# A change to a kernel

A Trainium2 kernel in raw Bass for eight cores. Each change is traced through the code before it is run; then its result is given, and at the end why.

## The inputs

From the reference program:

~~~python
kernel_name = 'mk_prb_d1_jaxref_2048_850e49'
def setup_inputs(seed: int = 0):
    np.random.seed(seed)
    _w = jnp.asarray
    def _L0_attn_setup():
        import jax, jax.numpy as jnp
        import numpy as np
        EMBED_DIM = 2048
        NUM_HEADS = 16
        HEAD_DIM = EMBED_DIM // NUM_HEADS
        KV_C = 512
        Q_C = 1536
        B, S = (2, 2048)
        SCALE = 1.0 / np.sqrt(HEAD_DIM)
        key = jax.random.key(seed)
        ks = jax.random.split(key, 6)
        init = lambda k, shape: jax.random.normal(k, shape, dtype=jnp.float32) / np.sqrt(shape[1])
        return {'x': jax.random.normal(ks[0], (B, S, EMBED_DIM), dtype=jnp.float32), 'w_dq': init(ks[1], (Q_C, EMBED_DIM)), 'w_uq': init(ks[2], (NUM_HEADS * HEAD_DIM, Q_C)), 'w_dkv': init(ks[3], (KV_C, EMBED_DIM)), 'w_ukv': init(ks[4], (2 * NUM_HEADS * HEAD_DIM, KV_C)), 'w_out': init(ks[5], (EMBED_DIM, EMBED_DIM))}
    _L0_attn_in = _L0_attn_setup()
    def _L0_ffn_setup():
        import jax, jax.numpy as jnp
        import numpy as np
        EPS = 1e-05
        def _weight_quant(w):
            scale = jnp.clip(jnp.mean(jnp.abs(w)), EPS, None)
            wq = jnp.clip(jnp.round(w / scale), -1.0, 1.0) * scale
            return w + jax.lax.stop_gradient(wq - w)
        def _act_quant(x):
            scale = 127.0 / jnp.clip(jnp.max(jnp.abs(x), axis=-1, keepdims=True), EPS, None)
            xq = jnp.clip(jnp.round(x * scale), -128.0, 127.0) / scale
            return x + jax.lax.stop_gradient(xq - x)
        def _bitlinear(x, w):
            return jnp.einsum('...i,oi->...o', _act_quant(x), _weight_quant(w))
        key = jax.random.key(seed)
        k1, k2, k3, k4 = jax.random.split(key, 4)
        d_model, d_ffn = (2048, 8192)
        B, S = (4, 2048)
        x = jax.random.normal(k1, (B, S, d_model), dtype=jnp.float32)
        w_gate = jax.random.normal(k2, (d_ffn, d_model), dtype=jnp.float32) * d_model ** (-0.5)
        w_up = jax.random.normal(k3, (d_ffn, d_model), dtype=jnp.float32) * d_model ** (-0.5)
        w_down = jax.random.normal(k4, (d_model, d_ffn), dtype=jnp.float32) * d_ffn ** (-0.5)
        return {'x': x, 'w_gate': w_gate, 'w_up': w_up, 'w_down': w_down}
    _L0_ffn_in = _L0_ffn_setup()
    _d = {
        "L0_attn_x": _L0_attn_in["x"],
        "L0_attn_w_dq": _L0_attn_in["w_dq"],
        "L0_attn_w_uq": _L0_attn_in["w_uq"],
        "L0_attn_w_dkv": _L0_attn_in["w_dkv"],
        "L0_attn_w_ukv": _L0_attn_in["w_ukv"],
        "L0_attn_w_out": _L0_attn_in["w_out"],
        "L0_ffn_w_gate": _L0_ffn_in["w_gate"],
        "L0_ffn_w_up": _L0_ffn_in["w_up"],
        "L0_ffn_w_down": _L0_ffn_in["w_down"],
    }
    _x0 = _d["L0_attn_x"]
    _d["L0_attn_x"] = jax.random.normal(jax.random.fold_in(jax.random.key(seed), 1), (2, 4096, 2048), dtype=_x0.dtype)
    del _x0
    return _d
~~~

## The kernel

This version passes the check below. Parts that the changes do not touch are left out, as marked.

~~~python
import math
import contextlib
import numpy as np
import ml_dtypes
import concourse.bass as bass
import concourse.mybir as mybir
from concourse.bass_utils import run_bass_kernel_spmd
F32 = mybir.dt.float32
BF16 = mybir.dt.bfloat16
F16 = mybir.dt.float16
I32 = mybir.dt.int32
I16 = mybir.dt.int16
AF = mybir.ActivationFunctionType
ALU = mybir.AluOpType
AX = mybir.AxisListType.X
NCORES = 8
D = 2048
FD = 16
QCD = 12
KVCD = 4
HN = 16
FF = 8192
FH = FF // 128
NK = 4608
NKC = 36
NQ = 1024
NQT = 8
SCALE = 1.0 / math.sqrt(128.0)
F16B = 1536.0
EPS = 1e-5
# ... lines 31 to 34 left out
NW = float(D) * FF
TILES = [0, 4, 1, 5, 2, 6, 3, 7] + list(range(8, NKC))
def items_of(h):
    fl = [f for j in range(9) for f in (("k", h + 1, j), ("v", h + 1, j))] if h + 1 < HN else []
    return fl[:3] + [("o", h - 1, 0)] + fl[3:] if h >= 1 else fl
FIRST_ITEMS = [f for j in range(9) for f in (("k", 0, j), ("v", 0, j))]
ALL_ITEMS = FIRST_ITEMS + [f for h in range(HN) for f in items_of(h)] + [("o", HN - 1, 0)]
# ... lines 42 to 48 stand in the diff
V_AFTER = (1, 2, 4, 5, 7, 8, 10, 11, 13, 14, 16, 17)
S_AFTER = (3, 9, 15, 22, 29)
XR = 6
H_SLOT = [(p + 2) % 4 if p < 22 else p % 2 for p in range(FH // 2 - 2)]
H_USE = [1 + H_SLOT[:p].count(s) for p, s in enumerate(H_SLOT)]
H_PREV = [max([q for q in range(p) if H_SLOT[q] == s], default=None) for p, s in enumerate(H_SLOT)]
def h_place(n):
    return (n + 4) % FH
def build_nc():
# ... lines 58 to 61 left out
    wdkv_d = nc.dram_tensor("wdkvt", [KVCD, 128, D], F32, kind="ExternalInput").ap()
    wukv_d = nc.dram_tensor("wukvT", [512, 2 * D], F32, kind="ExternalInput").ap()
    wo_d = nc.dram_tensor("wot", [FD, 128, D], F32, kind="ExternalInput").ap()
    wg_d = nc.dram_tensor("wgt", [FH, 128, D], F32, kind="ExternalInput").ap()
    wu_d = nc.dram_tensor("wut", [FH, 128, D], F32, kind="ExternalInput").ap()
    wd_d = nc.dram_tensor("wdt", [FH, 128, D], F32, kind="ExternalInput").ap()
    xot_d = nc.dram_tensor("xot", [FD, 128, NQ], F32, kind="ExternalInput").ap()
    masks_d = nc.dram_tensor("masks", [128, 128], BF16, kind="ExternalInput").ap()
    ident_d = nc.dram_tensor("identc", [128, 128], BF16, kind="ExternalInput").ap()
    cid_d = nc.dram_tensor("cidc", [1, 8], I32, kind="ExternalInput").ap()
# ... lines 72 to 78 stand in the diff
    masksb = at("masksb", [128, 128], BF16, 206)
    qcur = at("qcur", [128, 2, NQ], BF16, 0.5)
    small = {}
    off = 4.5 * KB
    for name, shape, dt in (
            ("mv", [128, NKC, 2], F32), ("lnv", [128, NKC], F32), ("rstd", [128, NKC], F32),
            ("nbias", [128, NKC], F32), ("bst", [128, 2, 4, 6], F32), ("scq", [128, 8], F32),
            ("xnmax", [128, 8], F32), ("acc3", [128, 4], F32), ("thr", [128, 16], F32),
            ("sgs", [128, 8], F32),
            ("hlow", [128, 8], F32), ("vec", [128, 4, 8], F32), ("identf", [128, 128], F32), ("auxs", [128, 16], F32),
# ... lines 89 to 94 left out
    scq, xnmax, acc3, thr = small["scq"], small["xnmax"], small["acc3"], small["thr"]
    sgs, hlow = small["sgs"], small["hlow"]
    vec, identf, auxs, cpool = small["vec"], small["identf"], small["auxs"], small["cpool"]
    onesf, cids, rcp = small["onesf"], small["cids"], small["rcp"]
# ... lines 99 to 103 left out
    otall = at("otall", [128, HN, NQ], BF16, 76)
    xrs = tuple(at("xr%d" % i, [128, D], F32, kb) for i, kb in enumerate((44, 52, 60, 68, 152, 196)))
    xnf = at("xnf", [128, 2, FD, 512], BF16, 76)
    xnofm = at("xnofm", [128, FD, NQ], BF16, 108)
    xntb = at("xntb", [128, 3, D], BF16, 140)
    qcfm = at("qcfm", [128, QCD, NQ], BF16, 140)
    wdkv = at("wdkv", [128, KVCD, FD, 128], BF16, 164)
    wring = at("wring", [128, 4, D], BF16, 180)
    xo = at("xo", [128, 2, D], F32, 60)
    sfa, sfb = at("sfa", [128, D], F32, 180), at("sfb", [128, D], F32, 188)
# ... lines 114 to 141 stand in the diff
    qrow = at("qrow", [128, NQ], F32, 136)
    hqs = (at("hqa", [128, 34, NQ], BF16, 8), at("hqb", [128, 16, NQ], BF16, 76), at("hqc", [128, 14, NQ], BF16, 108))
    hqi = (at("hqai", [128, 34, NQ], I16, 8), at("hqbi", [128, 16, NQ], I16, 76), at("hqci", [128, 14, NQ], I16, 108))
    dgd = at("dgd", [128, 8, 128], F32, 128)
    aob = at("aob", [128, 2, NQ], BF16, 132)
    td1 = at("td1", [128, 2, 4, 4, 128], BF16, 158)
    td1i = at("td1i", [128, 2, D], I16, 158)
    dst = at("dst", [128, 2, D], F32, 166)
# ... lines 150 to 153 left out
    accTw = at("accTw", [128, 3, 128], F32, 206.25)
    pp = tuple(nc.alloc_psum_tensor("pp%d" % i, [128, 1024], F32) for i in range(4))
    banks = tuple(pp[i // 2][:, 512 * (i % 2):512 * (i % 2) + 512] for i in range(8))
# ... lines 157 to 159 left out
    def sem(name):
        return stack.enter_context(nc.semaphore(name))
# ... lines 162 to 166 left out
    tp_mm, tp_v, dkv_mm, dkv_s = sem("tp_mm"), sem("tp_v"), sem("dkv_mm"), sem("dkv_s")
    xo_ld, xqn_s, xqm_v, xq_sc, xqr_s, xq_v = ((sem("xo_ld0"), sem("xo_ld1")), sem("xqn_s"), sem("xqm_v"),
                                               sem("xq_sc"), sem("xqr_s"), sem("xq_v"))
    xt_mm, xt_v, xqs_o = sem("xt_mm"), sem("xt_v"), (sem("xqs_o0"), sem("xqs_o1"))
    qp_mm, qp_ev = sem("qp_mm"), sem("qp_ev")
    f_in, p_f = (sem("f_in0"), sem("f_in1")), sem("p_f")
    p_in, p_u = tuple(sem("p_in%d" % i) for i in range(4)), sem("p_u")
    v_in, p_v = tuple(sem("v_in%d" % i) for i in range(V_RING)), sem("p_v")
    s_in, p_s = tuple(sem("s_in%d" % i) for i in range(S_RING)), sem("p_s")
    pg_in, p_g, sd_v, sd_t = (sem("pg_in0"), sem("pg_in1")), sem("p_g"), sem("sd_v"), sem("sd_t")
    kv_mm, kv_ev = sem("kv_mm"), sem("kv_ev")
    sc_mm, ex_s, pv_mm = sem("sc_mm"), sem("ex_s"), sem("pv_mm")
    rc_v, nr_v, vo_v, t0_v, qw_v, qc_v = sem("rc_v"), sem("nr_v"), sem("vo_v"), sem("t0_v"), sem("qw_v"), sem("qc_v")
    op_mm, ao_v, ao_o = sem("op_mm"), sem("ao_v"), (sem("ao_o0"), sem("ao_o1"))
    wo_in = tuple(sem("wo_in%d" % i) for i in range(6))
    xqf_in, sc_v, sc_t, sg_v, sg_mm, sg_row = (sem("xqf_in"), sem("sc_v"), sem("sc_t"), sem("sg_v"),
# ... lines 183 to 190 stand in the diff
    hq_v, hq_s = sem("hq_v"), sem("hq_s")
    d_in, dt_s, dq_v = (sem("d_in0"), sem("d_in1")), sem("dt_s"), sem("dq_v")
    d1_mm, d2_mm, ym_v, yx_v, y_v = sem("d1_mm"), sem("d2_mm"), sem("ym_v"), sem("yx_v"), sem("y_v")
    xo_in, ao_in = (sem("xo_in0"), sem("xo_in1")), (sem("ao_in0"), sem("ao_in1"))
    y_o, y_l = tuple(sem("y_o%d" % i) for i in range(4)), sem("y_l")
    scale_blocks = [w[k] for w in (wg_d, wu_d, wd_d) for k in range(FH)]
    def acc_col(k, half=0):
        return accTw[:, k // 64, 2 * (k % 64) + half:2 * (k % 64) + half + 1]
    def heads_out(bank_no):
        return pp[bank_no // 2].ap()[:, 512 * (bank_no % 2):512 * (bank_no % 2) + 387].rearrange(
            "p (b c) -> p b c", c=129)
    sums_out = (heads_out(0), heads_out(2)[:, 0:2, :], heads_out(1))
    onrm_out = (onrm[:, 0:3, :], onrm.ap().rearrange("p (a b) c -> p a b c", b=4)[:, :, 3, :], onrm[:, 4:7, :])
    def hq(n):
# ... lines 205 to 210 stand in the diff
        return hqi[part][:, n - first, :]
    def sync_prog(e):
        e.dma_start(out=identb[:], in_=ident_d).then_inc(c_id, 16)
        for it in range(XR):
# ... lines 215 to 226 left out
        for k in range(NU):
            e.wait_ge(qp_mm, 2 * (QCD + 2 * k))
            if k >= 4:
                e.wait_ge(p_u, k - 3)
            e.dma_start(out=sring[:, k % 4, :], in_=scale_blocks[NF + k]).then_inc(p_in[k % 4], 16)
        e.wait_ge(p_u, NU)
        for b in range(NV):
# ... lines 234 to 244 stand in the diff
            elif n >= 4:
                e.wait_ge(gt_s, n - 3)
            e.dma_start(out=gst[:, n % 2, :], in_=wg_d[n]).then_inc(gw_in[n % 2], 16)
            if n in (2, 3):
                e.wait_ge(t0_v, 2 * n - 2)
            elif n >= 4:
                e.wait_ge(ut_s, n - 3)
            e.dma_start(out=ust[:, n % 2, :], in_=wu_d[n]).then_inc(uw_in[n % 2], 16)
        def load_h(p):
            if p == 0:
                e.wait_ge(hs_o[0], 16 * 15)
                e.wait_ge(hs_o[1], 16 * 15)
# ... lines 257 to 263 stand in the diff
                e.wait_ge(hq_v, 2 * H_PREV[p] + 6)
            e.dma_start(out=hpair[H_SLOT[p]].ap().rearrange("p a c -> p (a c)"), in_=hs_d[p]
# ... lines 266 to 272 stand in the diff
        for p in range(9):
            load_h(p)
        load_wd(0)
# ... lines 276 to 282 left out
        def load_y(oc):
            if oc == 0:
                e.wait_ge(d1_mm, 16)
                e.wait_ge(hq_v, FH)
# ... lines 287 to 300 left out
        for oc in range(4, FD):
# ... lines 302 to 309 left out
    def pool_prog(e):
# ... lines 311 to 321 left out
        for n in range(4, QCD + FD):
# ... lines 323 to 332 left out
            if n in (5, 8, 14, 17):
                cc = (5, 8, 14, 17).index(n)
                if cc == 2:
                    e.wait_ge(xqn_s, NQT)
                e.dma_start(out=wukv[:, cc, :], in_=wukv_d[cc * 128:(cc + 1) * 128, :]).then_inc(wu_c, 16)
        e.wait_ge(qp_mm, 2 * (QCD + FD))
        for b in range(NS):
            if b >= S_RING:
# ... lines 341 to 363 stand in the diff
            if oc + 6 < FD:
                e.dma_start(out=wob[:, oc % 6, :, :].rearrange("p f c -> p (f c)"), in_=wo_d[oc + 6]
                            ).then_inc(wo_in[oc % 6], 16)
        for oc in range(FD - 1):
            e.wait_ge(y_v, oc + 1)
            e.dma_start(out=y_d[oc * 128:(oc + 1) * 128, :], in_=hst[:, oc % 4, :]).then_inc(y_o[oc % 4], 16)
        e.wait_ge(y_v, FD)
        e.dma_start(out=y_d[128 * (FD - 1):128 * FD, 0:512], in_=hst[:, 3, 0:512]).then_inc(y_o[3], 16)
# ... lines 372 to 374 left out
    def act_prog(e):
        def dkv_evac(d):
            gi, cc = divmod(d, KVCD)
            e.wait_ge(dkv_mm, d + 1)
            e.activation(out=ckv[:, cc, gi * 512:(gi + 1) * 512], in_=banks[cc], func=AF.Identity).then_inc(dkv_s, 1)
        def abs_full(k, buf, ready, n, done):
            e.wait_ge(ready, n)
            e.activation(out=buf, in_=buf, func=AF.Abs, accum_out=acc_col(k)).then_inc(done, 1)
# ... lines 383 to 417 left out
        def abs_half(i):
# ... lines 419 to 421 left out
            e.activation(out=buf, in_=buf, func=AF.Abs, accum_out=acc_col(S_FIRST + b, half)).then_inc(p_s, 1)
        pk = 0
        for h in range(HN):
            for t in range(NKC):
# ... lines 426 to 430 left out
                e.activation(out=ptile[:, n % 4, q0:512], in_=banks[3 + n % 3][:, q0:512], func=AF.Exp, scale=SCALE,
                             bias=EXPB).then_inc(ex_s, 1)
                if t in S_AFTER and pk < 2 * NS:
                    abs_half(pk)
# ... lines 435 to 457 stand in the diff
            e.activation(out=hq(n), in_=hqint(n), func=AF.Identity).then_inc(hq_s, 1)
        def tern_wd(m, out):
            e.wait_ge(d_in[m % 2], 16 * (m // 2 + 1))
            e.wait_ge(sd_v, 4)
            e.activation(out=out, in_=dst[:, m % 2, :], func=AF.Identity, scale=thr[:, 2:3]).then_inc(dt_s, 1)
# ... lines 463 to 478 left out
    def dve_prog(e):
# ... lines 480 to 551 left out
        def abs_half(i):
            b, half = divmod(i, 2)
            e.wait_ge(v_in[b % V_RING], 16 * (b // V_RING + 1))
            e.reduce_sum(out=acc_col(V_FIRST + b, half), in_=svr[:, b % V_RING, 1024 * half:1024 * half + 1024],
                         axis=AX, apply_absolute_value=True).then_inc(p_v, 1)
# ... lines 557 to 581 left out
        def normalise(h):
            e.wait_ge(pv_mm, NKC * (h + 1))
            if h >= 1:
                e.wait_ge(kv_mm, ITEM_NO["o", h - 1, 0])
                e.wait_ge(nr_v, 3 * h)
# ... lines 587 to 589 left out
            for g in range(3):
                e.wait_ge(rc_v, 3 * h + g + 1)
                e.tensor_tensor(out=onrm_out[g], in0=sums_out[g][:, :, 0:128],
                                in1=cols[g].unsqueeze(2).to_broadcast([128, 2 if g == 1 else 3, 128]), op=ALU.mult
                                ).then_inc(nr_v, 1)
        def tern_first(n, gu):
            e.wait_ge((gw_in, uw_in)[gu][n], 16)
            e.tensor_scalar(out=twi[:, n, gu, :], in0=(gst, ust)[gu][:, n, :], scalar1=thr[:, gu:gu + 1],
                            scalar2=None, op0=ALU.mult).then_inc(t0_v, 1)
# ... lines 599 to 604 stand in the diff
            e.wait_ge(p_v, 2 * NV)
            e.wait_ge(p_s, 2 * NS)
            for mi in range(2):
                e.reduce_sum(out=acc3[:, mi:mi + 1], in_=accTw[:, mi, :], axis=AX).then_inc(sc_v, 1)
            e.wait_ge(sc_t, 1)
            e.tensor_copy(out=auxs[0:1, 4:6], in_=banks[7][0:1, 0:2]).then_inc(sc_v, 1)
        def weight_rows():
            e.wait_ge(sc_t, 2)
            e.tensor_scalar(out=auxs[:, 8:10], in0=banks[7][:, 0:2], scalar1=1.0 / NW, scalar2=EPS,
                            op0=ALU.mult, op1=ALU.max).then_inc(sc_v, 1)
            e.wait_ge(sc_v, 4)
            e.reciprocal(out=thr[:, 0:2], in_=auxs[:, 8:10]).then_inc(sc_v, 1)
# ... lines 617 to 641 left out
        for h in range(HN):
            if h >= 1:
                normalise(h - 1)
            for i, f in enumerate(items_of(h)):
                item_evac(f, 6 + ITEM_NO[f] % 2)
                if i == 4:
                    q_copy(h + 1)
                if i in V_AFTER and pk < 2 * NV:
                    abs_half(pk)
# ... lines 651 to 700 stand in the diff
            if s >= 4:
                e.wait_ge(hb_in[H_SLOT[p]], 16 * H_USE[p])
            src = hst[:, s, :] if s < 4 else hpair[H_SLOT[p]][:, half, :]
            if s == 34:
                e.wait_ge(op_mm, 2 * FD)
# ... lines 706 to 708 left out
            e.tensor_tensor(out=hqint(n), in0=src, in1=qrow[:], op=ALU.mult).then_inc(hq_v, 1)
        def clip_wd(m, out, src):
            e.wait_ge(dt_s, m + 1)
            e.tensor_scalar(out=out, in0=src, scalar1=-1.0, scalar2=1.0, op0=ALU.max, op1=ALU.min).then_inc(dq_v, 1)
        def clip1(b):
            clip_wd(b, td1[:, b % 2, :, :, :].rearrange("p f o c -> p (f o c)"), td1i[:, b % 2, :])
# ... lines 715 to 726 stand in the diff
        e.tensor_scalar(out=vec[:, 1, :], in0=vec[:, 0, :], scalar1=1.0 / 127.0, scalar2=None, op0=ALU.mult
# ... lines 728 to 734 stand in the diff
        e.scalar_tensor_tensor(out=thr[:, 7:8], in0=auxs[:, 10:11], scalar=1.0 / (127.0 * 127.0),
                               in1=auxs[:, 9:10], op0=ALU.mult, op1=ALU.mult).then_inc(sd_v, 1)
        e.wait_ge(sd_v, 5)
        e.wait_ge(hx_v, 4)
        e.reciprocal(out=vec[:, 2, :], in_=vec[:, 1, :]).then_inc(hx_v, 1)
        e.tensor_scalar(out=vec[:, 3, :], in0=vec[:, 3, :], scalar1=thr[:, 7:8], scalar2=None, op0=ALU.mult
                        ).then_inc(hx_v, 1)
        e.wait_ge(hx_v, 6)
        for t in range(8):
            e.tensor_scalar(out=dgh[:, t, :], in0=identf[:], scalar1=vec[:, 2, t:t + 1], scalar2=None,
                            op0=ALU.mult).then_inc(dg_v, 1)
# ... lines 746 to 755 stand in the diff
                ao_evac(oc)
            if oc == 0:
                for s in range(4):
# ... lines 759 to 798 left out
        for oc in range(4):
# ... lines 800 to 812 left out
        for oc in range(4, FD):
# ... lines 814 to 821 left out
    def pe_prog(e):
        e.wait_ge(c_id, 16)
        for i in range(NKC + 4):
            if i < NKC:
                e.wait_ge(xn_s, i + 1)
                for half in range(2):
                    if i >= 2:
                        e.wait_ge(tp_v, 2 * (i - 2) + half + 1)
                    for f in range(8):
                        fc = 8 * half + f
                        mm = e.transpose(out=tbanks[2 * (i % 2) + half][:, f * 128:(f + 1) * 128],
                                         in_=xntb[:, i % 3, fc * 128:(fc + 1) * 128], identity=identb[:])
                    mm.then_inc(tp_mm, 1)
            if i >= 4:
# ... lines 836 to 840 left out
                for fc in range(FD):
# ... lines 842 to 844 left out
                    mm = e.matmul(out=banks[cc], lhsT=wdkv[:, cc, fc, :], rhs=rhs,
# ... lines 846 to 848 left out
        def own_transpose(it):
            e.wait_ge(xq_v, it + 1)
            for half in range(2):
                if it >= 2:
                    e.wait_ge(xt_v, 2 * (it - 2) + half + 1)
                for f in range(8):
                    fc = 8 * half + f
                    mm = e.transpose(out=tbanks[2 * (it % 2) + half][:, f * 128:(f + 1) * 128],
# ... lines 857 to 859 left out
        for n in range(QCD + FD):
# ... lines 861 to 864 left out
            for half in range(2):
# ... lines 866 to 869 left out
                for fc in range(nch):
                    mm = e.matmul(out=banks[i % 4], lhsT=wring[:, n % 4, fc * 128:(fc + 1) * 128],
# ... lines 872 to 888 left out
        def fill_mm(f, bank_no, lo, hi):
            kind, i, j = f
            if kind == "o":
                if lo == 0:
                    e.wait_ge(nr_v, 3 * (i + 1))
                out = obank if bank_no == 3 else tbanks[bank_no - 4]
                for u in range(2 * lo, 2 * hi):
                    mm = e.transpose(out=out[:, 128 * u:128 * u + 128], in_=onrm[:, u, :], identity=identb[:])
            else:
                bank = banks[bank_no]
                for u in range(lo, hi):
                    if kind == "k":
                        mm = e.matmul(out=bank, lhsT=wukv[:, u, i * 128:(i + 1) * 128],
                                      rhs=ckv[:, u, j * 512:(j + 1) * 512], start=(u == 0), stop=(u == 3))
                    else:
                        for cc in range(KVCD):
                            mm = e.matmul(out=bank[:, 128 * u:128 * u + 128],
                                          lhsT=ckv[:, cc, (4 * j + u) * 128:(4 * j + u + 1) * 128],
                                          rhs=wukv[:, cc, D + i * 128:D + (i + 1) * 128],
                                          start=(cc == 0), stop=(cc == 3))
            if hi == 4:
                mm.then_inc(kv_mm, 1)
# ... lines 911 to 948 left out
        def weigh(n):
# ... lines 950 to 958 left out
            for b in range(key % 4 if key < 8 else 0, 4):
                mm = e.matmul(out=out_block(key, b), lhsT=ptile[:, n % 4, 128 * b:128 * b + 128],
# ... lines 961 to 984 left out
        for h in range(HN):
            items = items_of(h)
            for t in range(NKC):
# ... lines 988 to 995 left out
                for i, lo, hi in todo:
                    f = items[i]
                    if lo == 0:
                        e.wait_ge(kv_ev, ITEM_NO[f] - 2)
                    fill_mm(f, 6 + ITEM_NO[f] % 2, lo, hi)
# ... lines 1001 to 1054 stand in the diff
        for b in range(16):
            e.wait_ge(dq_v, b + 1)
            for hc in range(4 * b, 4 * b + 4):
                e.wait_ge(hq_s, h_place(hc) + 1)
                for o in range(4):
                    for half in range(2):
                        mm = e.matmul(out=banks[2 * o + half], lhsT=td1[:, b % 2, hc % 4, o, :],
                                      rhs=hq(hc)[:, half * 512:(half + 1) * 512], start=(hc == 0), stop=(hc == FH - 1))
            mm.then_inc(d1_mm, 1)
        for oc in range(4, FD - 1):
            e.wait_ge(ym_v, oc - 3)
            for q in range(4):
                m = 16 + 4 * (oc - 4) + q
                e.wait_ge(dq_v, m + 1)
                for hc in range(16 * q, 16 * q + 16):
                    for half in range(2):
                        mm = e.matmul(out=banks[2 * (oc % 4) + half], lhsT=td2[:, (m - 16) % 6, hc % 16, :],
# ... lines 1072 to 1074 left out
        for half in range(2):
            for hc in range(FH):
# ... lines 1077 to 1079 left out
                mm = e.matmul(out=banks[6 + half], lhsT=td2[:, (m - 16) % 6, hc % 16, :],
# ... lines 1081 to 1128 left out
        (b0, i0), (b1, i1) = halves_of(c)
# ... lines 1130 to 1142 left out
        (b0, i0), (b1, i1) = halves_of(c)
# ... lines 1144 to 1146 left out
~~~

## The check

Each version is built for the chip and then run in the instruction-level simulator with its race detector on. The run must end, and the outputs must be finite and agree with the reference within bounds. A version can fail by a data race, a semaphore race, a deadlock, NaN or inf, wrong values, a read of memory that it has not written, or a refusal by the build. The simulator fills memory that was never written with NaN and refuses most reads of bytes that still belong to an earlier tile.

## Change 1, to the kernel above

~~~diff
--- before.py
+++ after.py
@@ -42,7 +42,7 @@
 ITEM_NO = {f: i + 1 for i, f in enumerate(ALL_ITEMS)}
 NITEM = len(ALL_ITEMS)
 LAST_FILL = ITEM_NO["v", HN - 1, 8]
-NF, NU, NV, NS = 4, 8, 83, 35
+NF, NU, NV, NS = 4, 8, 87, 35
 NG = 3 * FH - NF - NU - NV - NS
 V_FIRST, S_FIRST, G_FIRST = NF + NU, NF + NU + NV, NF + NU + NV + NS
 V_RING, S_RING = 4, 2
@@ -72,7 +72,7 @@
     y_d = nc.dram_tensor("y", [D, NQ], F32, kind="ExternalOutput").ap()
     hs_d = nc.dram_tensor("hs", [FH // 2, 128, 2 * NQ], F32).ap()
     aos_d = nc.dram_tensor("aos", [FD, 128, NQ], BF16).ap()
-    xqs_d = nc.dram_tensor("xqs", [NQT, 128, D], BF16).ap()
+    xqs_d = nc.dram_tensor("xqs", [NQT, 128, D], F16).ap()
     def at(name, shape, dt, kb):
         return nc.alloc_sbuf_tensor_at(name, shape, dt, offset=SB0 + int(kb * KB))
     identb = at("identb", [128, 128], BF16, 0)
@@ -114,28 +114,32 @@
     xnq = at("xnq", [128, D], F32, 92)
     xqi = at("xqi", [128, D], I16, 100)
     xqt = at("xqt", [128, D], BF16, 104)
-    xqf = at("xqf", [128, 2, FD, 128], BF16, 196)
+    xqf = at("xqf", [128, 2, FD, 128], F16, 196)
     sring = at("sring", [128, 4, D], F32, 108)
     svr = at("svr", [128, V_RING, D], F32, 108)
     ssr = at("ssr", [128, S_RING, D], F32, 158)
-    sgb = at("sgb", [128, 2, D], F32, 124)
+    sgb = at("sgb", [128, 2, D], F32, 182)
     kg = at("kg", [128, 2, NK], BF16, 140)
     vg = at("vg", [128, 2, NKC, 130], BF16, 175.5)
     ptile = at("ptile", [128, 4, 512], BF16, 194)
     onrm = at("onrm", [128, 8, 128], BF16, 198)
     qdyn = at("qdyn", [128, 2, 3, 512], BF16, 200)
-    xqfm = at("xqfm", [128, NQT, FD, 128], BF16, 8)
+    xqfm = at("xqfm", [128, NQT, FD, 128], F16, 108)
+    tsum = at("tsum", [128, 3, 4, 8, 128], F16, 8)
     gst = at("gst", [128, 2, D], F32, 40)
     ust = at("ust", [128, 2, D], F32, 56)
     sgrow = at("sgrow", [128, NQ], F32, 72)
-    gs = at("gs", [128, 2, NQ], F32, 108)
-    hmx = at("hmx", [128, NQ], F32, 116)
-    hmn = at("hmn", [128, NQ], F32, 120)
+    gs = at("gs", [128, 2, NQ], F32, 198)
+    hmx = at("hmx", [128, NQ], F32, 32)
+    p1s = at("p1s", [128, 2, 512], F32, 36)
+    p7s = at("p7s", [128, 512], F32, 0.5)
+    qsn = at("qsn", [128, 512], F32, 156)
     dgh = at("dgh", [128, 8, 128], F32, 124)
-    dga = at("dga", [128, 8, 128], F32, 108)
+    dga = at("dga", [128, 8, 128], F32, 32)
     wob = at("wob", [128, 6, FD, 128], BF16, 182)
-    tw = at("tw", [128, 3, 2, FD, 128], BF16, 158)
-    twi = at("twi", [128, 3, 2, FD * 128], I16, 158)
+    tw = at("tw", [128, 2, 2, FD, 128], F16, 158)
+    twi = at("twi", [128, 2, 2, FD * 128], I16, 158)
+    ws = at("ws", [128, 4, 8, 128], F16, 174)
     hst = at("hst", [128, 4, NQ], F32, 140)
     hpair = tuple(at("hpair%d" % i, [128, 2, NQ], F32, kb) for i, kb in enumerate((140, 148, 108, 116)))
     drow = at("drow", [128, NQ], F32, 0.5)
@@ -183,8 +187,11 @@
                                                sem("sg_mm"), sem("sg_row"))
     gw_in, uw_in = (sem("gw_in0"), sem("gw_in1")), (sem("uw_in0"), sem("uw_in1"))
     gt_s, ut_s, tg_v, tu_v = sem("gt_s"), sem("ut_s"), sem("tg_v"), sem("tu_v")
-    g_mm, u_mm, gs_v, si_s, h_v, hm_v = (sem("g_mm"), sem("u_mm"), sem("gs_v"), sem("si_s"),
-                                         sem("h_v"), sem("hm_v"))
+    m1, m2, m3, m4, m5, m6, m7 = tuple(sem("m%d" % i) for i in range(1, 8))
+    ws1_v, ws2_v, ws3_v, ws4_v, ts_v = sem("ws1_v"), sem("ws2_v"), sem("ws3_v"), sem("ws4_v"), sem("ts_v")
+    s1_s, s7_s, sq_s, c11_v, c21_v, c22_v = (sem("s1_s"), sem("s7_s"), sem("sq_s"), sem("c11_v"),
+                                             sem("c21_v"), sem("c22_v"))
+    gs_v, si_s, h_v, ha_s, hm_v = sem("gs_v"), sem("si_s"), sem("h_v"), sem("ha_s"), sem("hm_v")
     hs_o = (sem("hs_o0"), sem("hs_o1"))
     hb_in = tuple(sem("hb_in%d" % i) for i in range(4))
     hx_t, hx_v, dg_v, row_mm, row_v = sem("hx_t"), sem("hx_v"), sem("dg_v"), sem("row_mm"), sem("row_v")
@@ -205,6 +212,12 @@
         n = h_place(n)
         part, first = (0, 0) if n < 34 else (1, 34) if n < 50 else (2, 50)
         return hqs[part][:, n - first, :]
+    def gate_w(n, k):
+        return tw[:, n % 2, 0, 8 * k:8 * k + 8, :]
+    def up_w(n, k):
+        return tw[:, n % 2, 1, 8 * k:8 * k + 8, :]
+    def own(half, k):
+        return xqfm[:, 4 * half:4 * half + 4, 8 * k:8 * k + 8, :]
     def hqint(n):
         n = h_place(n)
         part, first = (0, 0) if n < 34 else (1, 34) if n < 50 else (2, 50)
@@ -234,11 +247,12 @@
             if b >= V_RING:
                 e.wait_ge(p_v, 2 * (b - V_RING + 1))
             e.dma_start(out=svr[:, b % V_RING, :], in_=scale_blocks[V_FIRST + b]).then_inc(v_in[b % V_RING], 16)
-        e.wait_ge(kv_ev, LAST_FILL)
+        e.wait_ge(p_v, 2 * NV)
         e.wait_ge(xqs_o[0], 64)
         e.wait_ge(xqs_o[1], 64)
         e.dma_start(out=xqfm.ap().rearrange("p t f c -> p t (f c)"), in_=xqs_d.rearrange("t p c -> p t c")
                     ).then_inc(xqf_in, 16)
+        e.wait_ge(kv_ev, LAST_FILL)
         for n in range(FH):
             if n in (2, 3):
                 e.wait_ge(t0_v, 2 * n - 3)
@@ -257,7 +271,7 @@
                 e.wait_ge(h_v, FH)
             elif p == 1:
                 e.wait_ge(hx_t, 1)
-                e.wait_ge(hm_v, 2 * FH + 1)
+                e.wait_ge(hm_v, FH)
             elif p in (2, 3):
                 e.wait_ge(hq_v, 2 * (p - 1))
             else:
@@ -266,7 +280,7 @@
                         ).then_inc(hb_in[H_SLOT[p]], 16)
         def load_wd(m):
             if m == 0:
-                e.wait_ge(u_mm, FH)
+                e.wait_ge(m3, FH)
             if m >= 2:
                 e.wait_ge(dt_s, m - 1)
             e.dma_start(out=dst[:, m % 2, :], in_=wd_d[m]).then_inc(d_in[m % 2], 16)
@@ -341,23 +355,24 @@
                 e.wait_ge(p_s, 2 * (b - S_RING + 1))
             e.dma_start(out=ssr[:, b % S_RING, :], in_=scale_blocks[S_FIRST + b]).then_inc(s_in[b % S_RING], 16)
         e.wait_ge(pv_mm, NKC * HN)
-        for oc in range(6):
-            if oc == 4:
-                e.wait_ge(kv_mm, NITEM)
-            e.dma_start(out=wob[:, oc, :, :].rearrange("p f c -> p (f c)"), in_=wo_d[oc]).then_inc(wo_in[oc], 16)
-        e.wait_ge(p_v, 2 * NV)
-        e.wait_ge(p_s, 2 * NS)
         for j in range(2):
             e.dma_start(out=sgb[:, j, :], in_=scale_blocks[G_FIRST + j]).then_inc(pg_in[j], 16)
-        for n in range(FH):
-            e.wait_ge(h_v, n + 1)
-            if n % 2 == 1 and n < FH - 4:
-                s = n // 2 % 2
-                e.dma_start(out=hs_d[n // 2], in_=hst[:, 2 * s:2 * s + 2, :].rearrange("p a c -> p (a c)")
+        for n in range(1, FH + 1):
+            if n + 1 < NG:
+                e.wait_ge(p_g, n)
+                e.dma_start(out=sgb[:, (n + 1) % 2, :], in_=scale_blocks[G_FIRST + n + 1]).then_inc(pg_in[(n + 1) % 2], 16)
+            if n == NG + 2:
+                e.wait_ge(p_g, NG)
+                for oc in range(4):
+                    e.dma_start(out=wob[:, oc, :, :].rearrange("p f c -> p (f c)"), in_=wo_d[oc]).then_inc(wo_in[oc], 16)
+            e.wait_ge(h_v, n)
+            if n % 2 == 0 and n <= FH - 4:
+                s = (n // 2 - 1) % 2
+                e.dma_start(out=hs_d[n // 2 - 1], in_=hst[:, 2 * s:2 * s + 2, :].rearrange("p a c -> p (a c)")
                             ).then_inc(hs_o[s], 16)
-            if 4 <= n < NG + 2:
-                e.wait_ge(p_g, n - 3)
-                e.dma_start(out=sgb[:, n % 2, :], in_=scale_blocks[G_FIRST + n - 2]).then_inc(pg_in[n % 2], 16)
+        e.wait_ge(hm_v, FH)
+        for oc in range(4, 6):
+            e.dma_start(out=wob[:, oc, :, :].rearrange("p f c -> p (f c)"), in_=wo_d[oc]).then_inc(wo_in[oc], 16)
         for oc in range(FD):
             e.wait_ge(ao_v, oc + 1)
             e.dma_start(out=aos_d[oc], in_=aob[:, oc % 2, :]).then_inc(ao_o[oc % 2], 16)
@@ -435,23 +450,46 @@
                     pk += 1
         assert pk == 2 * NS
         e.wait_ge(pv_mm, NKC * HN)
-        for st in range(FH + 4):
-            if 2 <= st < FH:
-                if st >= 3:
-                    e.wait_ge(u_mm, st - 2)
-                e.wait_ge(gw_in[st % 2], 16 * (st // 2 + 1))
-                e.activation(out=twi[:, st % 3, 0, :], in_=gst[:, st % 2, :], func=AF.Identity, scale=thr[:, 0:1]
+        def h_abs(n):
+            e.wait_ge(h_v, n + 1)
+            e.activation(out=gs[:, n % 2, :], in_=hst[:, n % 4, :], func=AF.Abs).then_inc(ha_s, 1)
+        for st in range(FH + 1):
+            if st >= 2:
+                h_abs(st - 2)
+            if st < FH:
+                e.wait_ge(m1, st + 1)
+                if st >= 2:
+                    e.wait_ge(c11_v, st - 1)
+                e.activation(out=p1s[:, st % 2, :], in_=banks[6 + st % 2], func=AF.Identity).then_inc(s1_s, 1)
+                e.wait_ge(m7, st + 1)
+                if st >= 1:
+                    e.wait_ge(c22_v, st)
+                e.activation(out=p7s[:], in_=banks[4 + st % 2], func=AF.Identity).then_inc(s7_s, 1)
+            if 1 <= st < NG + 1:
+                n = st - 1
+                abs_full(G_FIRST + n, sgb[:, n % 2, :], pg_in[n % 2], 16 * (n // 2 + 1), p_g)
+            if st >= 1:
+                n = st - 1
+                e.wait_ge(gs_v, 2 * n + 2)
+                e.activation(out=gs[:, n % 2, :], in_=gs[:, n % 2, :], func=AF.Silu).then_inc(si_s, 1)
+            if st < FH:
+                e.wait_ge(m6, st + 1)
+                if st >= 1:
+                    e.wait_ge(c21_v, st)
+                e.activation(out=qsn[:], in_=banks[6 + st % 2], func=AF.Identity).then_inc(sq_s, 1)
+            if st + 2 < FH:
+                n = st + 2
+                e.wait_ge(gw_in[n % 2], 16 * (n // 2 + 1))
+                e.wait_ge(m2, n - 1)
+                e.wait_ge(ws4_v, n - 1)
+                e.activation(out=twi[:, n % 2, 0, :], in_=gst[:, n % 2, :], func=AF.Identity, scale=thr[:, 0:1]
                              ).then_inc(gt_s, 1)
-                e.wait_ge(uw_in[st % 2], 16 * (st // 2 + 1))
-                e.activation(out=twi[:, st % 3, 1, :], in_=ust[:, st % 2, :], func=AF.Identity, scale=thr[:, 1:2]
+                e.wait_ge(uw_in[n % 2], 16 * (n // 2 + 1))
+                e.wait_ge(m4, n - 1)
+                e.wait_ge(ws1_v, n - 1)
+                e.activation(out=twi[:, n % 2, 1, :], in_=ust[:, n % 2, :], func=AF.Identity, scale=thr[:, 1:2]
                              ).then_inc(ut_s, 1)
-            if 2 <= st < FH + 2:
-                n = st - 2
-                e.wait_ge(gs_v, n + 1)
-                e.activation(out=gs[:, n % 2, :], in_=gs[:, n % 2, :], func=AF.Silu).then_inc(si_s, 1)
-            if 6 <= st < NG + 6:
-                n = st - 6
-                abs_full(G_FIRST + n, sgb[:, n % 2, :], pg_in[n % 2], 16 * (n // 2 + 1), p_g)
+        h_abs(FH - 1)
         def hq_float(s):
             n = (s - 4) % FH
             e.wait_ge(hq_v, s + 1)
@@ -599,6 +637,94 @@
             e.wait_ge(t0_v, 2 * n + gu + 1)
             e.tensor_scalar(out=tw[:, n, gu, :, :].rearrange("p f c -> p (f c)"), in0=twi[:, n, gu, :],
                             scalar1=-1.0, scalar2=1.0, op0=ALU.max, op1=ALU.min).then_inc((tg_v, tu_v)[gu], 1)
+        def clip_gate(n):
+            e.wait_ge(gt_s, n - 1)
+            e.tensor_scalar(out=tw[:, n % 2, 0, :, :].rearrange("p f c -> p (f c)"), in0=twi[:, n % 2, 0, :],
+                            scalar1=-1.0, scalar2=1.0, op0=ALU.max, op1=ALU.min).then_inc(tg_v, 1)
+        def clip_up(n):
+            e.wait_ge(ut_s, n - 1)
+            e.tensor_scalar(out=tw[:, n % 2, 1, :, :].rearrange("p f c -> p (f c)"), in0=twi[:, n % 2, 1, :],
+                            scalar1=-1.0, scalar2=1.0, op0=ALU.max, op1=ALU.min).then_inc(tu_v, 1)
+        def s3_sum(n):
+            e.wait_ge(tg_v, n + 1)
+            e.wait_ge(tu_v, n + 1)
+            if n >= 1:
+                e.wait_ge(m7, n)
+            e.tensor_tensor(out=ws[:, 2, :, :], in0=gate_w(n, 0), in1=up_w(n, 0), op=ALU.subtract).then_inc(ws3_v, 1)
+        def s2_sum(n):
+            e.wait_ge(ws3_v, n + 1)
+            if n >= 1:
+                e.wait_ge(m6, n)
+                e.wait_ge(ws4_v, n)
+            e.tensor_tensor(out=ws[:, 1, :, :], in0=up_w(n, 1), in1=ws[:, 2, :, :], op=ALU.subtract).then_inc(ws2_v, 1)
+        def s1_sum(n):
+            if n >= 1:
+                e.wait_ge(m5, n)
+            e.tensor_tensor(out=ws[:, 0, :, :], in0=up_w(n, 0), in1=up_w(n, 1), op=ALU.add).then_inc(ws1_v, 1)
+        def s4_sum(n):
+            e.wait_ge(ws2_v, n + 1)
+            if n >= 1:
+                e.wait_ge(m3, n)
+            e.tensor_tensor(out=ws[:, 3, :, :], in0=gate_w(n, 1), in1=ws[:, 1, :, :], op=ALU.subtract).then_inc(ws4_v, 1)
+        def gate_first(n):
+            e.wait_ge(m2, n + 1)
+            e.wait_ge(s1_s, n + 1)
+            if n >= 2:
+                e.wait_ge(hm_v, n - 1)
+            e.tensor_tensor(out=gs[:, n % 2, 0:512], in0=banks[n % 2], in1=p1s[:, n % 2, :], op=ALU.add
+                            ).then_inc(c11_v, 1)
+        def gate_scale(n, half):
+            if half == 0:
+                e.wait_ge(c11_v, n + 1)
+                e.tensor_tensor(out=gs[:, n % 2, 0:512], in0=gs[:, n % 2, 0:512], in1=sgrow[:, 0:512], op=ALU.mult
+                                ).then_inc(gs_v, 1)
+            else:
+                e.wait_ge(m3, n + 1)
+                e.tensor_tensor(out=gs[:, n % 2, 512:1024], in0=banks[6 + n % 2], in1=sgrow[:, 512:1024], op=ALU.mult
+                                ).then_inc(gs_v, 1)
+        def up_second(n):
+            e.wait_ge(m5, n + 1)
+            e.wait_ge(s7_s, n + 1)
+            if n >= 4:
+                e.wait_ge(hs_o[n // 2 % 2], 16 * (n // 4))
+                e.wait_ge(ha_s, n - 3)
+            e.tensor_tensor(out=hst[:, n % 4, 512:1024], in0=banks[6 + n % 2], in1=p7s[:], op=ALU.add
+                            ).then_inc(c22_v, 1)
+        def up_first(n):
+            e.wait_ge(m4, n + 1)
+            e.wait_ge(sq_s, n + 1)
+            e.tensor_tensor(out=hst[:, n % 4, 0:512], in0=banks[4 + n % 2], in1=qsn[:], op=ALU.add
+                            ).then_inc(c21_v, 1)
+        def hidden(n):
+            e.wait_ge(si_s, n + 1)
+            e.wait_ge(c21_v, n + 1)
+            e.wait_ge(c22_v, n + 1)
+            e.tensor_tensor(out=hst[:, n % 4, :], in0=hst[:, n % 4, :], in1=gs[:, n % 2, :], op=ALU.mult
+                            ).then_inc(h_v, 1)
+        def largest(n):
+            e.wait_ge(ha_s, n + 1)
+            if n == 0:
+                e.tensor_copy(out=hmx[:], in_=gs[:, 0, :]).then_inc(hm_v, 1)
+            else:
+                e.wait_ge(hm_v, n)
+                e.tensor_tensor(out=hmx[:], in0=gs[:, n % 2, :], in1=hmx[:], op=ALU.max).then_inc(hm_v, 1)
+        def own_sums():
+            e.wait_ge(xqf_in, 16)
+            e.wait_ge(kv_ev, LAST_FILL)
+            e.tensor_tensor(out=tsum[:, 0, :, :, :].rearrange("p t f c -> p t (f c)"),
+                            in0=own(1, 0).rearrange("p t f c -> p t (f c)"),
+                            in1=own(0, 0).rearrange("p t f c -> p t (f c)"), op=ALU.subtract).then_inc(ts_v, 1)
+            e.wait_ge(ts_v, 1)
+            e.tensor_tensor(out=tsum[:, 1, :, :, :].rearrange("p t f c -> p t (f c)"),
+                            in0=own(1, 1).rearrange("p t f c -> p t (f c)"),
+                            in1=tsum[:, 0, :, :, :].rearrange("p t f c -> p t (f c)"), op=ALU.subtract).then_inc(ts_v, 1)
+            e.tensor_tensor(out=own(1, 0).rearrange("p t f c -> p t (f c)"),
+                            in0=own(1, 1).rearrange("p t f c -> p t (f c)"),
+                            in1=own(1, 0).rearrange("p t f c -> p t (f c)"), op=ALU.subtract).then_inc(ts_v, 1)
+            e.wait_ge(ts_v, 2)
+            e.tensor_tensor(out=tsum[:, 2, :, :, :].rearrange("p t f c -> p t (f c)"),
+                            in0=own(0, 1).rearrange("p t f c -> p t (f c)"),
+                            in1=tsum[:, 1, :, :, :].rearrange("p t f c -> p t (f c)"), op=ALU.subtract).then_inc(ts_v, 1)
         def weight_scales():
             e.wait_ge(p_f, NF)
             e.wait_ge(p_u, NU)
@@ -651,50 +777,52 @@
                     pk += 1
         assert pk == 2 * NV
         weight_scales()
+        own_sums()
         weight_rows()
-        for n in range(2):
-            tern_first(n, 0)
-            tern_first(n, 1)
+        tern_first(0, 0)
+        tern_first(0, 1)
+        s3_sum(0)
+        s2_sum(0)
+        s1_sum(0)
+        s4_sum(0)
         normalise(HN - 1)
         item_evac(("o", HN - 1, 0), 3)
-        for st in range(FH + 2):
-            if 2 <= st < FH:
-                e.wait_ge(gt_s, st - 1)
-                e.tensor_scalar(out=tw[:, st % 3, 0, :, :].rearrange("p f c -> p (f c)"), in0=twi[:, st % 3, 0, :],
-                                scalar1=-1.0, scalar2=1.0, op0=ALU.max, op1=ALU.min).then_inc(tg_v, 1)
-                e.wait_ge(ut_s, st - 1)
-                e.tensor_scalar(out=tw[:, st % 3, 1, :, :].rearrange("p f c -> p (f c)"), in0=twi[:, st % 3, 1, :],
-                                scalar1=-1.0, scalar2=1.0, op0=ALU.max, op1=ALU.min).then_inc(tu_v, 1)
+        tern_first(1, 0)
+        tern_first(1, 1)
+        for st in range(FH + 1):
+            if st == FH:
+                e.wait_ge(p_g, NG)
+                e.reduce_sum(out=acc3[:, 2:3], in_=accTw[:, 2, :], axis=AX).then_inc(sd_v, 1)
+            if st >= 1:
+                up_second(st - 1)
+            if 1 <= st < FH:
+                s1_sum(st)
+            if 2 <= st + 1 < FH:
+                clip_up(st + 1)
+            if st >= 1:
+                gate_first(st - 1)
+                up_first(st - 1)
+                gate_scale(st - 1, 0)
+            if st + 1 < FH:
+                s3_sum(st + 1)
+            if st >= 1:
+                gate_scale(st - 1, 1)
             if st >= 2:
-                n = st - 2
-                e.wait_ge(g_mm, n + 1)
-                if n >= 2:
-                    e.wait_ge(h_v, n - 1)
-                e.tensor_tensor(out=gs[:, n % 2, :], in0=pp[2 * ((n + 1) % 2)][:], in1=sgrow[:], op=ALU.mult
-                                ).then_inc(gs_v, 1)
-                e.wait_ge(si_s, n + 1)
-                e.wait_ge(u_mm, n + 1)
-                if n >= 4:
-                    e.wait_ge(hs_o[n // 2 % 2], 16 * (n // 4))
-                    e.wait_ge(hm_v, 2 * (n - 3))
-                e.tensor_tensor(out=hst[:, n % 4, :], in0=pp[2 * ((n + 1) % 2) + 1][:], in1=gs[:, n % 2, :], op=ALU.mult
-                                ).then_inc(h_v, 1)
-                e.wait_ge(h_v, n + 1)
-                if n == 0:
-                    e.tensor_copy(out=hmx[:], in_=hst[:, 0, :]).then_inc(hm_v, 1)
-                    e.tensor_copy(out=hmn[:], in_=hst[:, 0, :]).then_inc(hm_v, 1)
-                else:
-                    e.wait_ge(hm_v, 2 * n)
-                    e.tensor_tensor(out=hmx[:], in0=hst[:, n % 4, :], in1=hmx[:], op=ALU.max).then_inc(hm_v, 1)
-                    e.tensor_tensor(out=hmn[:], in0=hst[:, n % 4, :], in1=hmn[:], op=ALU.min).then_inc(hm_v, 1)
-        e.wait_ge(hm_v, 2 * FH)
-        e.scalar_tensor_tensor(out=hmx[:], in0=hmn[:], scalar=-1.0, in1=hmx[:], op0=ALU.mult, op1=ALU.max
-                               ).then_inc(hm_v, 1)
+                largest(st - 2)
+            if 1 <= st < FH:
+                s4_sum(st)
+            if st + 1 < FH:
+                s2_sum(st + 1)
+            if st >= 1:
+                hidden(st - 1)
+            if st + 2 < FH:
+                clip_gate(st + 2)
+        largest(FH - 1)
         def ao_evac(oc):
             e.wait_ge(op_mm, 2 * oc + 2)
             if oc >= 2:
                 e.wait_ge(ao_o[oc % 2], 16 * (oc // 2))
-            e.tensor_copy(out=aob[:, oc % 2, :], in_=pp[2 + oc % 2][:]).then_inc(ao_v, 1)
+            e.tensor_copy(out=aob[:, oc % 2, :], in_=pp[(oc + 1) % 2][:]).then_inc(ao_v, 1)
         def hq_round(s):
             n = (s - 4) % FH
             p, half = divmod(n, 2)
@@ -715,12 +843,11 @@
         def clip2(m):
             sl = (m - 16) % 6
             clip_wd(m, td2[:, sl, :, :].rearrange("p f c -> p (f c)"), td2i[:, sl, :])
-        e.wait_ge(p_g, NG)
-        e.reduce_sum(out=acc3[:, 2:3], in_=accTw[:, 2, :], axis=AX).then_inc(sd_v, 1)
+        ao_evac(0)
         e.wait_ge(sd_t, 1)
-        e.tensor_copy(out=auxs[0:1, 6:7], in_=pp[1][0:1, 0:1]).then_inc(sd_v, 1)
+        e.tensor_copy(out=auxs[0:1, 6:7], in_=pp[3][0:1, 0:1]).then_inc(sd_v, 1)
         e.wait_ge(hx_t, 1)
-        e.reduce_max(out=vec[:, 0, :], in_=pp[0].ap().rearrange("p (t c) -> p t c", c=128), axis=AX).then_inc(hx_v, 1)
+        e.reduce_max(out=vec[:, 0, :], in_=pp[2].ap().rearrange("p (t c) -> p t c", c=128), axis=AX).then_inc(hx_v, 1)
         e.wait_ge(hx_v, 1)
         e.tensor_tensor(out=vec[:, 0, :], in0=vec[:, 0, :], in1=hlow[:], op=ALU.max).then_inc(hx_v, 1)
         e.wait_ge(hx_v, 2)
@@ -728,7 +855,7 @@
                         ).then_inc(hx_v, 1)
         e.tensor_tensor(out=vec[:, 3, :], in0=vec[:, 0, :], in1=xnmax[:], op=ALU.mult).then_inc(hx_v, 1)
         e.wait_ge(sd_t, 2)
-        e.tensor_scalar(out=auxs[:, 10:11], in0=pp[1][:, 512:513], scalar1=1.0 / NW, scalar2=EPS,
+        e.tensor_scalar(out=auxs[:, 10:11], in0=pp[3][:, 512:513], scalar1=1.0 / NW, scalar2=EPS,
                         op0=ALU.mult, op1=ALU.max).then_inc(sd_v, 1)
         e.wait_ge(sd_v, 3)
         e.reciprocal(out=thr[:, 2:3], in_=auxs[:, 10:11]).then_inc(sd_v, 1)
@@ -746,10 +873,9 @@
         for t in range(8):
             e.tensor_scalar(out=dgd[:, t, :], in0=identf[:], scalar1=vec[:, 3, t:t + 1], scalar2=None,
                             op0=ALU.mult).then_inc(dg_v, 1)
-        ao_evac(0)
         e.wait_ge(row_mm, 1)
-        e.tensor_copy(out=qrow[:], in_=pp[0][:]).then_inc(row_v, 1)
-        e.tensor_copy(out=drow[:], in_=pp[1][:]).then_inc(row_v, 1)
+        e.tensor_copy(out=qrow[:], in_=pp[2][:]).then_inc(row_v, 1)
+        e.tensor_copy(out=drow[:], in_=pp[3][:]).then_inc(row_v, 1)
         e.wait_ge(row_v, 2)
         for oc in range(FD):
             if oc >= 1:
@@ -1001,54 +1127,99 @@
                 weigh(n)
                 if h == HN - 1:
                     scale_step(t)
+        def product(bank_no, weights, tokens, start, done):
+            for fc in range(8):
+                mm = e.matmul(out=banks[bank_no], lhsT=weights[:, fc, :], rhs=tokens[:, :, fc, :],
+                              start=(start and fc == 0), stop=(fc == 7), skip_group_check=True)
+            mm.then_inc(done, 1)
+        def prod1(n):
+            e.wait_ge(tg_v, n + 1)
+            if n >= 2:
+                e.wait_ge(gs_v, 2 * n - 2)
+            product(6 + n % 2, gate_w(n, 0), own(0, 0), True, m1)
+        def prod7(n):
+            e.wait_ge(ws3_v, n + 1)
+            if n >= 2:
+                e.wait_ge(c21_v, n - 1)
+            product(4 + n % 2, ws[:, 2, :, :], own(1, 0), True, m7)
+        def prod3(n):
+            e.wait_ge(ws4_v, n + 1)
+            e.wait_ge(c22_v, n + 1)
+            product(6 + n % 2, ws[:, 3, :, :], own(1, 1), False, m3)
+        def prod6(n):
+            e.wait_ge(ws2_v, n + 1)
+            e.wait_ge(s1_s, n + 1)
+            product(6 + n % 2, ws[:, 1, :, :], tsum[:, 1, :, :, :], False, m6)
+        def prod2(n):
+            if n >= 2:
+                e.wait_ge(c11_v, n - 1)
+            product(n % 2, gate_w(n, 1), own(0, 1), True, m2)
+        def prod4(n):
+            e.wait_ge(tu_v, n + 1)
+            e.wait_ge(s7_s, n + 1)
+            product(4 + n % 2, up_w(n, 1), tsum[:, 2, :, :, :], False, m4)
+        def prod5(n):
+            e.wait_ge(ws1_v, n + 1)
+            e.wait_ge(sq_s, n + 1)
+            product(6 + n % 2, ws[:, 0, :, :], tsum[:, 0, :, :, :], False, m5)
         e.wait_ge(xqf_in, 16)
+        e.wait_ge(kv_ev, NITEM - 1)
+        e.wait_ge(ts_v, 4)
+        e.wait_ge(sg_row, 2)
         for n in range(FH):
-            for gu in range(2):
-                e.wait_ge((tg_v, tu_v)[gu], n + 1)
-                if n >= 2:
-                    e.wait_ge((gs_v, h_v)[gu], n - 1)
-                elif n == 1:
-                    e.wait_ge((nr_v, kv_ev)[gu], (3 * HN, NITEM)[gu])
-                b0 = 4 * ((n + 1) % 2) + 2 * gu
-                for fc in range(FD):
-                    for half in range(2):
-                        mm = e.matmul(out=banks[b0 + half], lhsT=tw[:, n % 3, gu, fc, :],
-                                      rhs=xqfm[:, 4 * half:4 * half + 4, fc, :],
-                                      start=(fc == 0), stop=(fc == FD - 1))
-                mm.then_inc((g_mm, u_mm)[gu], 1)
-                if n == 0 and gu == 0:
-                    fill_mm(("o", HN - 1, 0), 3, 0, 4)
+            prod1(n)
+            prod7(n)
+            if n >= 1:
+                prod3(n - 1)
+            else:
+                fill_mm(("o", HN - 1, 0), 3, 0, 4)
+            prod6(n)
+            prod2(n)
+            prod4(n)
+            prod5(n)
+        def out_half(oc, half):
+            for ic in range(FD):
+                mm = e.matmul(out=banks[2 * ((oc + 1) % 2) + half], lhsT=wob[:, oc % 6, ic, :],
+                              rhs=otall[:, ic, half * 512:(half + 1) * 512],
+                              start=(ic == 0), stop=(ic == FD - 1))
+            mm.then_inc(op_mm, 1)
         def out_proj(oc):
             e.wait_ge(wo_in[oc % 6], 16 * (oc // 6 + 1))
             if oc >= 2:
                 e.wait_ge(ao_v, oc - 1)
-            for half in range(2):
-                for ic in range(FD):
-                    mm = e.matmul(out=banks[4 + 2 * (oc % 2) + half], lhsT=wob[:, oc % 6, ic, :],
-                                  rhs=otall[:, ic, half * 512:(half + 1) * 512],
-                                  start=(ic == 0), stop=(ic == FD - 1))
-                mm.then_inc(op_mm, 1)
-        e.wait_ge(h_v, FH - 1)
-        out_proj(0)
+            out_half(oc, 0)
+            out_half(oc, 1)
+        e.wait_ge(kv_ev, NITEM)
+        e.wait_ge(wo_in[0], 16)
+        out_half(0, 0)
+        prod3(FH - 1)
+        out_half(0, 1)
+        e.wait_ge(c11_v, FH)
+        e.wait_ge(wo_in[1], 16)
+        out_half(1, 0)
         e.wait_ge(h_v, FH)
         e.wait_ge(sd_v, 1)
-        e.matmul(out=pp[1][0:1, 0:1], lhsT=onesf[:, 0:1], rhs=acc3[:, 2:3], start=True, stop=True).then_inc(sd_t, 1)
-        e.wait_ge(hm_v, 2 * FH + 1)
+        e.matmul(out=pp[3][0:1, 0:1], lhsT=onesf[:, 0:1], rhs=acc3[:, 2:3], start=True, stop=True).then_inc(sd_t, 1)
+        e.wait_ge(hm_v, FH)
         for t in range(8):
-            mm = e.transpose(out=pp[0][:, t * 128:(t + 1) * 128], in_=hmx[:, t * 128:(t + 1) * 128], identity=identf[:])
+            mm = e.transpose(out=pp[2][:, t * 128:(t + 1) * 128], in_=hmx[:, t * 128:(t + 1) * 128], identity=identf[:])
         mm.then_inc(hx_t, 1)
+        out_half(1, 1)
         e.wait_ge(sd_v, 2)
-        e.matmul(out=pp[1][:, 512:513], lhsT=onesf[0:1, :], rhs=auxs[0:1, 6:7], start=True, stop=True).then_inc(sd_t, 1)
-        out_proj(1)
+        e.matmul(out=pp[3][:, 512:513], lhsT=onesf[0:1, :], rhs=auxs[0:1, 6:7], start=True, stop=True).then_inc(sd_t, 1)
+        e.wait_ge(wo_in[2], 16)
+        e.wait_ge(ao_v, 1)
+        out_half(2, 0)
         e.wait_ge(dg_v, 16)
         for half in range(2):
-            e.matmul(out=banks[half], lhsT=onesf[:],
+            e.matmul(out=banks[4 + half], lhsT=onesf[:],
                      rhs=dgh[:, 4 * half:4 * half + 4, :].rearrange("p t c -> p (t c)"), start=True, stop=True)
         for half in range(2):
-            mm = e.matmul(out=banks[2 + half], lhsT=onesf[:],
+            mm = e.matmul(out=banks[6 + half], lhsT=onesf[:],
                           rhs=dgd[:, 4 * half:4 * half + 4, :].rearrange("p t c -> p (t c)"), start=True, stop=True)
         mm.then_inc(row_mm, 1)
-        for oc in range(2, FD):
+        out_half(2, 1)
+        for oc in range(3, FD):
             out_proj(oc)
         e.wait_ge(ao_v, FD)
         e.wait_ge(row_v, 2)
~~~

### Trace

1. Hunks in order.
 - `NV` 83→87; NG becomes 192-4-8-87-35 = 58.
 - `xqs_d`, `xqf`, `xqfm` become F16; `xqfm` moves from 8 to 108 KiB.
 - `sgb` to 182, `gs` to 198, `hmx` and `dga` to 32. New `tsum` (8), `p1s` (36), `p7s` (0.5), `qsn` (156), `ws` (174). `tw` has two slots.
 - New semaphores `m1`..`m7`, `ws*_v`, `ts_v`, `s1_s`, `s7_s`, `sq_s`, `c*_v`, `ha_s`.
 - sync: `xqfm` load after `p_v`; `load_h` waits `hm_v` FH; `load_wd` waits `m3`.
 - pool: scale blocks, `hs_d` stores and `wob` loads rearranged.
 - ACT, DVE, PE: gate and up become seven products in banks 0, 1 and 4 to 7; output projection moves to banks 0 to 3, the final scales to `pp[2]`, `pp[3]`.

2. Algebra. With A11, A12 the gate halves, A21, A22 the up halves: `ws[2]`=A11-A21, `ws[1]`=A22-A11+A21, `ws[0]`=A21+A22, `ws[3]`=A12-`ws[1]`. Tokens: T1=B12-B11, T2=B22-T1, `own(1,0)` becomes T3=B22-B12, `tsum[2]`=B21-T2. Gate first half is P1+P2 (`gate_first`). Bank 6 collects P1+P6+P5+P3, the gate second half. `up_first` is P1+P6+P7+A22(B21-T2); `up_second` is P1+P6+P5+P7. These are Winograd's four blocks. Quantised tokens reach about 127, so token sums stay near 508, exact in F16; products sum exactly in fp32. Values hold.

3. Does the assert `pk == 2 * NV` hold with 174 halves? `items_of(h)` has 18 items for h=0 and 19 for h=1..14, each meeting all 12 `V_AFTER` indices: 15*12=180. h=15 has one item. 174 fits.

4. Bytes. `tsum` 24 KiB: 8-32; `hmx` 32-36; `p1s` 36-40; `gst` 40. `xqfm` 108-140, `hst` 140-156, `qsn` 156-158, `tw` 158-174, `ws` 174-182, `sgb` 182-198, `gs` 198-206. The sets are disjoint in the loop.

5. Is `xqfm` loaded over live bytes? `svr` fills 108-140; the load follows `e.wait_ge(p_v, 2 * NV)`, the last reads. `tsum` over what stood at 8: `own_sums` waits `kv_ev` LAST_FILL, the same wait the old load there had. `dga` at 32 is written in unprinted lines; its old place was in `svr`, which dies only in `weight_scales`, so its write should follow `own_sums`. The unprinted lines prevent checking further.

6. `ws` is written before `normalise(HN - 1)`. Does that overwrite `vg` still being read? `vg` starts at 175.5; a slot is 36*130*2 = 9360 bytes, so slot 0 ends near 184.6 and slot 1 follows. `ws` ends at 182, inside slot 0. If slots alternate by head, head 15 uses slot 1, and head 14's reads are covered by `pv_mm` 540 that DVE met in `normalise(14)`. Closed as far as shown.

7. `sgb` spans `vg` and `ptile`; pool waits `pv_mm` NKC*HN first. `gs` lies over `onrm` and `qdyn`; `gate_first(0)` waits `m2` 1, and `prod2(0)` follows the last `fill_mm` on PE, whose matmuls complete in program order (Trainium skill, TensorE page).

8. The old n==1 waits on `nr_v` and `kv_ev` are gone. Can `prod2(0)` overwrite the bank 0 sums before `normalise(15)` reads them? `fill_mm` with lo == 0 waits `nr_v` 48 and stands before `prod2(0)`. Bank 3 is reused by `out_half(0, 1)` after `kv_ev` NITEM.

9. Banks at n. `prod1` into 6+n%2 waits `gs_v` 2n-2, the last read for n-2. `prod6` waits `s1_s`, `prod5` waits `sq_s`, `prod3` waits `c22_v`: each evacuation of the running sum ends before the next addition. `prod7` waits `c21_v` n-1, `prod4` waits `s7_s`, `prod2` waits `c11_v` n-1. Only P1, P7 and P2 carry start; every later product writes the same full bank, so the written bits are set and it adds. No collision.

10. Buffers. `p1s` waits `c11_v` st-1, `p7s` `c22_v` st, `qsn` `c21_v` st. ACT overwrites gate slot n%2 after `m2` n-1 and `ws4_v` n-1, up after `m4` and `ws1_v` n-1: all readers of n-2. `s3_sum(n+1)` rewrites `ws[2]`, which `s2_sum(n)` read: `s3_sum` waits `tg_v` n+2 from `clip_gate(n+1)`, issued after that read on strict-FIFO DVE, and `m7`. `s1_sum` reads `up_w` without its own `tu_v` wait, but `s3_sum` of the same n waited earlier on DVE.
 `gate_first(n)` waits `hm_v` n-1, the `largest(n-2)` read of the same `gs` slot; `h_abs(n)` waits `h_v` n+1. `up_second(4)` waits `hs_o[0]` 16 and `ha_s` 1; n=60 asks 240, the fifteenth store of slot 0.

11. Cycle? Stage 0: PE `prod1(0)`, `prod7(0)` need `tg_v` 1, `ws3_v` 1, both before `normalise(15)`. ACT stage 0 reaches the weight conversion with `m2` 1, `ws4_v` 1; DVE `clip_gate(2)` then sees `gt_s` 1. Stage 1: `up_second(0)` needs `m5` 1, from `ws1_v` 1 and `sq_s` 1. `clip_up(2)` needs `ut_s` 1 from ACT stage 0. `gate_scale(0,1)` needs `m3` 1: PE first runs `prod1(1)`, `prod7(1)`, fed by `tern_first(1)` and `s3_sum(1)` of stage 0. Middle stage 30: `gate_scale(29,1)` needs `prod3(29)` behind `prod7(30)`, which needs `s3_sum(30)` of stage 29 and `c21_v` 29. `clip_gate(32)` needs ACT stage 30, whose last DVE need is `s4_sum(30)`, earlier in the stage.
 Last: `prod3(63)` stands behind `out_half(0,0)` and `wo_in[0]`; pool loads it at n=60 after `p_g` 58 and `h_v` 59, both reached. No cycle.

12. Pool. Block n+1 goes to slot (n+1)%2 after `p_g` n, so block n-1 there is finished. `wob` 0..3 exactly replace `sgb` after `p_g` NG; 4 and 5 replace `gs` after `hm_v` FH.

13. Tail. `ao_evac(0)` writes `aob` at 132 inside `xqfm`; it waits `op_mm` 2, from `out_half(0,1)`, which follows `prod3(63)`. `pp[2]`, `pp[3]` are written after `h_v` FH, past all their readers. The row matmuls wait `dg_v` 16, past `reduce_max` and the scalar read. `load_h(0)` at 108 waits `h_v` FH, implying `m3` 64; `load_h(2)` over `hst` comes after `hm_v` FH, so the Abs reads are over. `sd_v` and `op_mm` counts keep their order.

14. Operands: each vector instruction has at most one PSUM input; matmul sides are both F16; `skip_group_check` marks the continued groups. `sg_row` 2 is produced in unprinted lines; nothing printed contradicts it.

15. Forecast: no fault followed. The riskiest access is `ws` over `vg` before the last `normalise`, closed by `normalise(14)`'s `pv_mm` wait; the remaining doubt lies in the unprinted scale lines. A pass is expected.

Verdict before the run: it passes the check (chance of passing: 82 in 100).

### Result

The version passed the check. It also gave the right result on a Trainium2 chip.

## Why change 1 passed

A near version failed with a data race:

~~~text
RaceCondition: Single-core race (core 0)
WRITE(wob_108) without proper synchronization with prior op WRITE(gs_101) which is Activation instruction #1321, but this WRITE is only synchronized with Activation instructions through #1320. The current op is SDMA packets on SWDGE queue 0 (qPoolDynamic) engines 0,1,2,3,4,5,6,7,8,9,10,11,12,13,14,15 (#176 on engine 0).
Prior Instruction I-9695 : ACT Activation out=[dt.float32@gs_101_set+1024:[[2048, 128], [1, 1024]]] in=[dt.float32@hst_112_set+3072:[[4096, 128], [1, 1024]], 0, 1, 0] func=ActivationFunctionType.Abs  update:S[ha_s]++1
[cut]
~~~

From that version to this one:

~~~diff
--- before.py
+++ after.py
@@ -371,4 +371,5 @@
                 e.dma_start(out=hs_d[n // 2 - 1], in_=hst[:, 2 * s:2 * s + 2, :].rearrange("p a c -> p (a c)")
                             ).then_inc(hs_o[s], 16)
+        e.wait_ge(hm_v, FH)
         for oc in range(4, 6):
             e.dma_start(out=wob[:, oc, :, :].rearrange("p f c -> p (f c)"), in_=wo_d[oc]).then_inc(wo_in[oc], 16)
~~~

The weakest place is the reuse of `gs` by `wob`. `gs` lies at 198 to 206 KiB. Each `wob` slot takes 4 KiB from 182 on, so slots 4 and 5 cover exactly `gs[:, 0]` and `gs[:, 1]`.

Pool leaves its loop with `h_v` at 64. That value implies Silu of n = 63, because `hidden(63)` waits `si_s` 64. It does not imply the closing `h_abs(FH - 1)`, which waits for that same `h_v` 64 and writes `gs[:, 1]`, nor `largest(FH - 1)`, which reads it.

The added `e.wait_ge(hm_v, FH)` covers both: `largest(63)` waits `ha_s` 64 before it raises `hm_v` to 64.

The near version lacks only this wait. Its message names an Abs write at `gs` offset 1024, which is slot 1, from `hst` offset 3072, which is slot 3. Both fit n = 63, likely `h_abs(63)`. "Only synchronized … through #1320" fits Silu(63), the instruction just before it on ACT; the `wob` write is likely slot 5.

The rule comes from the message: a DMA write must be ordered after every earlier write of its bytes. The Trainium skill's DMA page adds that DMA engines do not wait on semaphores, so the issuing queue must. The unguarded form on a chip: not run.

The trace in hindsight. The forecast was right. Step 12 decided it: "4 and 5 replace `gs` after `hm_v` FH". It did not say that the loop's `h_v` 64 falls short of the last Abs, and step 15 ranked `ws` over `vg` as riskiest, while the near version broke at `wob` over `gs`.



Recounted: 174 halves against 180 places, `tsum` 24 KiB, `vg` slot 9360 bytes, `hs_o[0]` 240 after fifteen stores, `nr_v` 48.

Step 5 on `dga`, step 6 on `vg` slots alternating by head, and step 14 on `sg_row` rested on left-out lines. The pass shows no fault there in the simulator, and the chip run gave the right result.

To carry over. When a DMA load reuses a scratch buffer after a software-pipelined loop, check that the wait before it covers the epilogue's last write and last read of that buffer, not only the loop's final result count.
